# A change to a kernel

A Trainium2 kernel in raw Bass. Each change is traced through the code before it is run; then its result is given, and at the end why.

## The inputs

From the reference program:

~~~python
kernel_name = 'mk_sandwich_d1_jaxref_r8_fc14f4'
~~~

The reference program's inputs, by name, type and shape:

~~~text
L0_attn_hidden_states: float32 [2, 1024, 512]
L0_attn_w_in: float32 [1284, 512]
L0_attn_conv_w: float32 [768, 4]
L0_attn_conv_b: float32 [768]
L0_attn_A_log: float32 [4]
L0_attn_D: float32 [4]
L0_attn_dt_bias: float32 [4]
L0_attn_w_out: float32 [512, 512]
L0_attn_ln1_w: float32 [512]
L0_attn_ln2_w: float32 [512]
L0_attn_gate_w: float32 [1792, 512]
L0_attn_up_w: float32 [1792, 512]
L0_attn_down_w: float32 [512, 1792]
L0_ffn_W_res: float32 [16, 512]
L0_ffn_W_pre: float32 [4, 512]
L0_ffn_W_post: float32 [4, 512]
L0_ffn_H_res_base: float32 [4, 4]
L0_ffn_H_pre_base: float32 [4]
L0_ffn_H_post_base: float32 [4]
L0_ffn_gate: float32 [1]
L0_ffn_W_branch: float32 [128, 128]
~~~

## The kernel

This version passes the check below. Parts that the changes do not touch are left out, as marked.

~~~python
from contextlib import ExitStack
import concourse.bass as bass
from concourse import mybir
F32 = mybir.dt.float32
F32R = mybir.dt.float32r
ACT = mybir.ActivationFunctionType
ALU = mybir.AluOpType
AX = mybir.AxisListType
P = 128
D = 512
KD = D // P
H = 4
INTER = 1792
NJ = INTER // P
TOK = 2048
BATCHES = 2
TA = 256
CA = TA // P
NA = TOK // TA
TB = 512
CB = TB // P
NB = TOK // TB
# ... lines 23 to 26 left out
NLOG = 24
SINK = 50
# ... lines 29 to 31 left out
SHIFT = 80.0
SCALE_UP = 5.5406223843935098e34
# ... lines 34 to 40 stand in the diff
    names = " ".join("bcde"[:len(ap.shape) - 2])
    return ap[bass.ds(m, 1)].rearrange(f"a p {names} -> (a p) {names}") if len(ap.shape) == 3 else \
        ap[bass.ds(m, 1)].squeeze(0)
class Steps:
    def __init__(self, eng, sem, per_tile):
        self.eng, self.sem, self.per_tile, self.k, self.m = eng, sem, per_tile, 0, 0
    def begin(self, m):
        self.m, self.k = m, 0
    def done(self, ins):
        ins.then_inc(self.sem, 1)
        self.k += 1
    def wait(self, back=0):
        self.eng.wait_ge(self.sem, self.m * self.per_tile + (self.k - back))
    def end(self):
        assert self.k == self.per_tile, (self.k, self.per_tile)
def heads(ap):
    return ap.rearrange("p (h q) -> p h q", h=H)
def mamba_mlp_mhc(nc, x, w_in, w_dt, conv_w, conv_b, w_out, gate_w, up_w, down_w, ln_w,
# ... lines 59 to 64 left out
    out_b = out.rearrange("(m t p) d -> m p t d", t=CB, p=P)
    h_scr_b = h_scr.rearrange("(m u) p t d -> m u p t d", u=2)
    h2t_scr_b = h2t_scr.rearrange("(m u) p k q -> m u p k q", u=2)
    with ExitStack() as whole:
        def sem(name):
            return whole.enter_context(nc.semaphore(name))
        def sb(stack, name, shape, dt=F32):
            return stack.enter_context(nc.sbuf_tensor(name, shape, dt))
        ident = sb(whole, "ident", [P, P])
# ... lines 74 to 76 left out
        halfc = sb(whole, "halfc", [P, CB])
        idle = sb(whole, "idle", [P, 1])
        epsc = sb(whole, "epsc", [P, CB])
        epsm = sb(whole, "epsm", [P, CB])
        gate_hi = sb(whole, "gate_hi", [P, NJ, KD * P], F32R)
        gate_lo = sb(whole, "gate_lo", [P, NJ, KD * P], F32R)
        banks = [whole.enter_context(nc.psum_tensor(f"bank{i}", [P, 512], F32)) for i in range(8)]
        with ExitStack() as st:
# ... lines 85 to 203 left out
            with nc.Block() as block:
                @block.sync
                def _(sp):
# ... lines 207 to 214 left out
                    for n, (kind, a, c0, w) in enumerate(pieces):
                        if n >= 2:
                            sp.wait_ge(wlo, n - 1)
                        src = w_in[:, a, c0:c0 + w] if kind == "in" else gate_w[:, a, :]
                        sp.dma_start(w_raw[:, n % 2, 0:w], src).then_inc(wraw_in[n % 2], 16)
                    def load_x(m, q):
                        sp.wait_ge(u_ready, (m - 2) * CA + CA)
                        sp.dma_start(x_t[:, q, :, :], at_tile(x_a, m)).then_inc(x_in[q], 16)
                    def store(m):
                        sp.wait_ge(h2_ready, m * CA + CA)
                        sp.dma_start(at_tile(h_scr, m), h[:, :, :]).then_inc(a_out, 16)
                        sp.wait_ge(h2t_ready, m * 2 + 2)
                        sp.dma_start(at_tile(h2t_scr, m), h2t[:, :, :]).then_inc(a_out, 16)
# ... lines 228 to 334 left out
                def _(act):
# ... lines 336 to 396 left out
                    for n_, (kind, r, c0, w) in enumerate(pieces):
                        act.wait_ge(wraw_in[n_ % 2], 16 * (n_ // 2 + 1))
                        if kind == "in":
                            a.activation(win_hi[:, r, c0:c0 + w], w_raw[:, n_ % 2, 0:w], ACT.Copy,
                                         scale=ln_sb[:, r:r + 1]).then_inc(whi, 1)
                        else:
                            for k in range(KD):
                                ins = a.activation(gate_hi[:, r, k * P:k * P + P],
                                                   w_raw[:, n_ % 2, k * P:k * P + P], ACT.Copy,
                                                   scale=ln_sb[:, KD + k:KD + k + 1])
# ... lines 407 to 451 left out
                def _(dve):
# ... lines 453 to 493 left out
                    def conv(m, q, g):
# ... lines 495 to 499 left out
                        for tap in range(TAPS - 1, -1, -1):
                            for ch in (2 * g, 2 * g + 1):
                                src = xraw[:, ch, tap:tap + TA]
# ... lines 503 to 510 left out
                    def xbc_silu(m, q):
                        dve.wait_ge(xtanh, m + 1)
                        flat = xbc[:, q, :, :].rearrange("p c q -> p (c q)")
# ... lines 514 to 586 left out
                    def state_update(m, q, c):
                        dve.wait_ge(st_done, m * CA + c + 1)
                        dve.wait_ge(cd_ready, m * CA + c + 1)
                        last = q == 1 and c == CA - 1
                        for hh in range(H):
                            ins = v.scalar_tensor_tensor(state[:, hh * P:hh * P + P], state[:, hh * P:hh * P + P],
# ... lines 593 to 613 left out
                    for n_, (kind, r, c0, w) in enumerate(pieces):
# ... lines 615 to 620 left out
                        else:
                            for k in range(KD):
                                ins = v.scalar_tensor_tensor(gate_lo[:, r, k * P:k * P + P],
# ... lines 624 to 628 left out
                        if n_ == PIN - 1:
                            dve.wait_ge(su_a, 3)
                            for k in range(KD):
                                ins = v.scalar_tensor_tensor(wdt_lo[:, k, :], wdt_raw[:, k, :],
# ... lines 633 to 680 left out
                def _(pe):
                    t_ = nc.tensor
# ... lines 683 to 694 left out
                    def in_proj(m, q, g):
# ... lines 696 to 702 left out
                        bank = b_ip[(q + g) % 2]
# ... lines 704 to 802 left out
        with ExitStack() as st:
# ... lines 804 to 809 left out
            hm = sb(st, "hm", [P, CB, D])
            x1 = sb(st, "x1", [P, CB, D])
            xn = sb(st, "xn", [P, CB, D])
# ... lines 813 to 843 stand in the diff
            k_in = sem("b_constants_loaded")
            ur_in = [sem("up_raw_loaded_0"), sem("up_raw_loaded_1")]
# ... lines 846 to 850 left out
            xb_in = sem("x_again_loaded")
            hh_ready = sem("h2_hi_ready")
# ... lines 853 to 860 stand in the diff
            c_step = sem("mhc_vector_steps")
            mom_b = sem("mlp_output_moments_ready")
# ... lines 863 to 867 left out
            xn_ready = sem("streams_ready")
            xt_done = sem("streams_transposed")
            xt_ready = sem("streams_transpose_copied")
            lg_done = sem("logits_done")
            sm_in = sem("softmax_inputs_ready")
            sm_exp = sem("softmax_exps_ready")
            z_in = sem("sinkhorn_inputs_ready")
            z_exp = sem("sinkhorn_exps_ready")
            xp_ready = sem("x_pre_ready")
            xpt_done = sem("x_pre_transposed")
            xpt_ready = sem("x_pre_transpose_copied")
            br_done = sem("branch_product_done")
            mom_f = sem("mix_moments_ready")
# ... lines 881 to 887 stand in the diff
                    def load_h2(m):
                        if not (isinstance(m, int) and m == 0):
                            sp.wait_ge(hl_ready, m * KD)
                        for uu in range(2):
                            sp.dma_start(h2_raw[:, :, uu * TA:uu * TA + TA],
                                         at_tile(h2t_scr_b[:, uu], m)).then_inc(h2_in, 16)
                    def load_hm(m):
                        if not (isinstance(m, int) and m == 0):
                            sp.wait_ge(x1_ready, m * CB)
                        for uu in range(2):
                            sp.dma_start(hm[:, 2 * uu:2 * uu + 2, :], at_tile(h_scr_b[:, uu], m))\
                                .then_inc(hm_in, 16)
                    def load_x(m):
                        if not (isinstance(m, int) and m == 0):
                            sp.wait_ge(fin, m * CB)
                        sp.dma_start(x1[:, :, :], at_tile(x_b, m)).then_inc(xb_in, 16)
# ... lines 904 to 910 stand in the diff
                    for j in range(NJ):
                        if j >= 2:
                            sp.wait_ge(up_l, j - 1)
                        sp.dma_start(up_raw[:, j % 2, :], up_w[:, j, :]).then_inc(ur_in[j % 2], 16)
# ... lines 915 to 928 stand in the diff
                    def out_scale(m):
                        pool.wait_ge(mom_b, m * CB + CB)
                        g.tensor_tensor(bv[:, :], bm[:, :, 1], epsc[:, :], ALU.add).then_inc(lnb, 1)
                        pool.wait_ge(lnb, m * 2 + 1)
                        g.tensor_tensor(br[:, :], bv[:, :], halfc[:, :], ALU.pow).then_inc(lnb, 1)
                    def x1_add(m):
                        pool.wait_ge(xb_in, m * 16 + 16)
                        for t in range(CB):
                            pool.wait_ge(nb_ready, m * CB + t + 1)
                            g.tensor_tensor(x1[:, t, :], x1[:, t, :], hm[:, t, :], ALU.add).then_inc(x1_ready, 1)
                    def x1_scales(m):
# ... lines 940 to 943 left out
                        s.wait()
                        s.done(g.tensor_tensor(br[:, :], bv[:, :], halfc[:, :], ALU.pow))
                        s.wait()
                        s.done(g.tensor_tensor(bq[:, :], br[:, :], br[:, :], ALU.mult))
                        s.wait()
                        s.done(g.tensor_tensor(bq[:, :], bq[:, :], bm[:, :, 1], ALU.mult))
                        s.wait()
                        s.done(g.tensor_tensor(bq[:, :], bq[:, :], epsm[:, :], ALU.add))
# ... lines 952 to 976 stand in the diff
                def _(act):
                    a = nc.scalar
                    for j in range(NJ):
# ... lines 980 to 984 left out
                        if j == 0:
                            a.activation(sg[:, 0:1], rows_sb[:, 16:17], ACT.Exp, scale=-1.0).then_inc(b_su, 1)
# ... lines 987 to 989 left out
                    def h2_high(m):
                        act.wait_ge(h2_in, m * 32 + 32)
# ... lines 992 to 1002 stand in the diff
                        if not (isinstance(m, int) and i == 0):
                            act.wait_ge(lg_done, i)
                        a.copy(tr[:, :], b_tr[:, :]).then_inc(xt_ready, 1)
                    def softmax_exp(m):
                        act.wait_ge(sm_in, m + 1)
                        a.activation(sm[:, :, :], sm[:, :, :], ACT.Exp).then_inc(sm_exp, 1)
                    def sink_exp(m):
                        act.wait_ge(z_in, m + 1)
                        a.activation(ze[:, :, :, :], zl[:, :, :, :], ACT.Exp).then_inc(z_exp, 1)
                        act.wait_ge(z_in, m + 1)
                        a.activation(pm[:, :, :, :], pm[:, :, :, :], ACT.Exp).then_inc(z_exp, 1)
                    def xpre_copy(m, t):
                        i = m * CB + t
                        act.wait_ge(xpt_done, i + 1)
                        if t > 0:
                            act.wait_ge(br_done, i)
# ... lines 1019 to 1037 stand in the diff
                        body(m, True, True, m - 1)
                    body(0, False, True, NB - 1)
                @block.vector
                def _(dve):
                    v = nc.vector
                    PER = CSTEPS
                    for j in range(NJ):
                        dve.wait_ge(up_h, j + 1)
                        for k in range(KD):
                            ins = v.scalar_tensor_tensor(up_lo[:, j, k * P:k * P + P],
# ... lines 1048 to 1066 left out
                    after(v.tensor_scalar(sg[:, 3:4], sg[:, 2:3], -1.0, 1.0, ALU.mult, ALU.add))
                    after(v.memset(eye[:, :, :, :], 0.0))
                    for i in range(4):
                        after(v.tensor_scalar(eye[:, i, :, i], eye[:, i, :, i], sg[:, 3:4], None, ALU.add))
                    def h2_low(m):
                        for k in range(KD):
# ... lines 1073 to 1089 stand in the diff
                        dve.wait_ge(hm_in, m * 32 + 32)
                        for t in range(CB):
                            v.tensor_tensor(hm[:, t, :], b_down[t][:, :], hm[:, t, :], ALU.add)\
                                .then_inc(mo_ready, 1)
                    s = Steps(dve, c_step, PER)
                    def step(ins, wait=True):
                        s.done(ins)
                        if wait:
                            s.wait()
                    def norm_out(m):
                        for t in range(CB):
                            dve.wait_ge(mo_ready, m * CB + t + 1)
                            step(v.bn_stats(b6[:, t, :], hm[:, t, :]), wait=False)
                        s.wait()
                        v.memset(idle[:, :], 0.0)
                        for t in range(CB):
                            v.bn_aggr(bm[:, t, :], b6[:, t, :]).then_inc(mom_b, 1)
                        dve.wait_ge(lnb, m * 2 + 2)
                        for t in range(CB):
                            v.tensor_scalar(hm[:, t, :], hm[:, t, :], bm[:, t, 0:1], br[:, t:t + 1],
                                            ALU.subtract, ALU.mult).then_inc(nb_ready, 1)
# ... lines 1111 to 1122 left out
                    def logits(m):
                        dve.wait_ge(lnx, m * 6 + 6)
                        dve.wait_ge(lg_done, m * CB + CB)
                        for t in range(CB):
                            step(v.scalar_tensor_tensor(lg[:, t, :], b_lg[:, t * NLOG:(t + 1) * NLOG],
                                                        bx[:, t:t + 1], rows_sb[:, 17:17 + NLOG],
                                                        ALU.mult, ALU.add), wait=(t == CB - 1))
                        pp = lg[:, :, 16:24].rearrange("p t (s j) -> p t s j", s=2)
                        sm4 = sm[:, :, :].rearrange("p t (s j) -> p t s j", s=2)
                        mx = smx[:, :, :].rearrange("p t (s o) -> p t s o", o=1)
# ... lines 1133 to 1154 stand in the diff
                        dve.wait_ge(sm_exp, m + 1)
                        step(v.tensor_reduce(smx[:, :, :], sm4, AX.X, ALU.add))
                        step(v.reciprocal(smx[:, :, :], smx[:, :, :]))
# ... lines 1158 to 1222 stand in the diff
                            k = halves[0]
                            if k % 2 == 0:
                                sink_row()
# ... lines 1226 to 1276 stand in the diff
                                n += 1
# ... lines 1278 to 1288 stand in the diff
                            pe.wait_ge(up_l, j + 1)
                        if not (isinstance(m, int) and i == 0):
                            pe.wait_ge(glu_ready, i)
                        product(m, j, b_up, up_hi, up_lo, up_done)
                    def down(m, j):
                        i = m * NJ + j
                        pe.wait_ge(glu_ready, i + 1)
                        if j == 0:
                            if isinstance(m, int) and m == 0:
                                pe.wait_ge(k_in, 16 * (2 + NJ))
                            else:
                                pe.wait_ge(mo_ready, m * CB)
                        for t in range(CB):
# ... lines 1302 to 1342 stand in the diff
                    with pe.Fori(1, NB) as m:
                        body(m, True, True, m - 1, False)
                    body(0, False, True, NB - 1, False)
# ... lines 1346 to 1384 left out
~~~

## The check

Each version is built for the chip and then run in the instruction-level simulator with its race detector on. The run must end, and the outputs must be finite and agree with the reference within bounds. A version can fail by a data race, a semaphore race, a deadlock, NaN or inf, wrong values, a read of memory that it has not written, or a refusal by the build. The simulator fills memory that was never written with NaN and refuses most reads of bytes that still belong to an earlier tile. The race detector takes semaphore waits and drains, with what follows from them, as order. Queue order serves between TensorE's matmuls and transposes, except in the row-tile case below; on another engine it does not order a compute instruction's write after an earlier compute instruction's read, whatever the distance. It also counts as data races, when nothing orders them, two engines on one PSUM bank and 32-partition quadrant, reads included; two matmuls from different row tiles of one tiling mode into one bank and quadrant; and two Pool instructions in which different Q7 cores both read or both write the same 16 partitions, the cores being counted from each operand's start partition. A wait on an engine's compute instruction covers its earlier compute instructions. Most reads of SBUF or PSUM bytes last written under another tensor's name are refused, padding included.

## Change 1, to the kernel above

~~~diff
--- before.py
+++ after.py
@@ -34,7 +34,7 @@
 LN1P_TERMS = 8
 SU_G = 14
 SU_V = 4
-CSTEPS = 2 * CB + (2 * CB + 4) + 6 + 3 * (2 * SINK - 1) + 1 + CB * (3 + 16 + 4 + 1)
+CSTEPS = 2 * CB + (2 * CB + 7) + 3 + 6 + 6 * (2 * SINK - 1) + 3 * CB + 16 * (CB - 1) + CB
 def at_tile(ap, m):
     if isinstance(m, int):
         return ap[m]
@@ -813,31 +813,31 @@
             th = sb(st, "th", [P, TB])
             glu = sb(st, "glu", [P, 2, TB])
             tr = sb(st, "tr", [P, D])
-            mix = sb(st, "mix", [P, 2, D])
+            prod = tr
+            mix = sb(st, "mix", [P, CB, D])
             up_raw = mix
             wlog = sb(st, "wlog", [P, KD, NLOG])
             wbr = sb(st, "wbr", [P, P])
-            xpre = sb(st, "xpre", [P, P])
             sg = sb(st, "sg", [P, 4])
-            eye = sb(st, "eye", [P, 4, CB, 4])
+            eye = sb(st, "eye", [P, 4, 2, 4])
             b6 = sb(st, "b6", [P, CB, 6])
             bm = sb(st, "bm", [P, CB, 2])
             bv = sb(st, "bv", [P, CB])
             br = sb(st, "br", [P, CB])
             bq = sb(st, "bq", [P, CB])
             bx = sb(st, "bx", [P, CB])
-            f6 = sb(st, "f6", [P, 2, 6])
-            fm = sb(st, "fm", [P, 2, 2])
-            fv = sb(st, "fv", [P, 2])
-            fr = sb(st, "fr", [P, 2])
+            f6 = sb(st, "f6", [P, CB, 6])
+            fm = sb(st, "fm", [P, CB, 2])
+            fv = sb(st, "fv", [P, CB])
+            fr = sb(st, "fr", [P, CB])
             lg = sb(st, "lg", [P, CB, NLOG])
             sm = sb(st, "sm", [P, CB, 8])
             smx = sb(st, "smx", [P, CB, 2])
-            zl = sb(st, "zl", [P, 4, CB, 4])
-            ze = sb(st, "ze", [P, 4, CB, 4])
-            pm = sb(st, "pm", [P, 4, CB, 4])
-            rowv = sb(st, "rowv", [P, 4, CB])
-            colv = sb(st, "colv", [P, CB, 4])
+            zl = sb(st, "zl", [P, 2, 4, 2, 4])
+            ze = sb(st, "ze", [P, 2, 4, 2, 4])
+            pm = sb(st, "pm", [P, 2, 4, 2, 4])
+            rowv = sb(st, "rowv", [P, 2, 4, 2])
+            colv = sb(st, "colv", [P, 2, 2, 4])
             b_gate, b_up = banks[0], banks[1]
             b_down = banks[2:6]
             b_tr, b_lg = banks[6], banks[7]
@@ -853,8 +853,7 @@
             hl_ready = sem("h2_lo_ready")
             gate_done = sem("gate_product_done")
             up_done = sem("up_product_done")
-            th_ready = sem("gate_tanh_ready")
-            s1_ready = sem("gate_silu_ready")
+            th_ready = sem("gate_silu_ready")
             glu_ready = sem("glu_ready")
             down_done = sem("down_product_done")
             mo_ready = sem("mlp_output_ready")
@@ -881,7 +880,10 @@
             lnf = sem("mix_scale_ready")
             fin_n = sem("mix_normalized")
             fin = sem("tile_output_ready")
-            b_out = [sem("even_outputs_stored"), sem("odd_outputs_stored")]
+            hres_ready = sem("stream_mixers_ready")
+            ym_ready = sem("branch_share_ready")
+            pool_mix = sem("gpsimd_mixing_steps")
+            b_out = sem("outputs_stored")
             with nc.Block() as block:
                 @block.sync
                 def _(sp):
@@ -904,7 +906,7 @@
                     def store(m):
                         for t in range(CB):
                             sp.wait_ge(fin, m * CB + t + 1)
-                            sp.dma_start(at_tile(out_b[:, :, t], m), mix[:, t % 2, :]).then_inc(b_out[t % 2], 16)
+                            sp.dma_start(at_tile(out_b[:, :, t], m), mix[:, t, :]).then_inc(b_out, 16)
                     load_h2(0)
                     sp.dma_start(wlog[:, :, :], w_logit).then_inc(k_in, 16)
                     sp.dma_start(wbr[:, :], w_branch).then_inc(k_in, 16)
@@ -915,14 +917,17 @@
                         sp.dma_start(down_sb[:, j, :], down_w[:, j, :]).then_inc(k_in, 16)
                     load_hm(0)
                     load_x(0)
-                    with sp.Fori(1, NB) as m:
-                        load_h2(m)
+                    load_h2(1)
+                    with sp.Fori(1, NB - 1) as m:
                         load_hm(m)
+                        load_h2(m + 1)
                         store(m - 1)
                         load_x(m)
+                    load_hm(NB - 1)
+                    store(NB - 2)
+                    load_x(NB - 1)
                     store(NB - 1)
-                    for half in b_out:
-                        sp.wait_ge(half, 16 * TOK // P // 2)
+                    sp.wait_ge(b_out, 16 * TOK // P)
                 @block.gpsimd
                 def _(pool):
                     g = nc.gpsimd
@@ -952,25 +957,43 @@
                         s.wait()
                         s.done(g.tensor_tensor(bx[:, :], bq[:, :], halfc[:, :], ALU.pow))
                         s.end()
+                    def pool_mixing(m):
+                        t = CB - 1
+                        s = Steps(pool, pool_mix, 8)
+                        s.begin(m)
+                        pool.wait_ge(hres_ready, m * 2 + 2)
+                        pool.wait_ge(ym_ready, m * CB + CB)
+                        for jj in range(4):
+                            hcol = pm[:, t // 2, :, t % 2, jj:jj + 1].broadcast_to([P, 4, P])
+                            xj = xn[:, t, jj * P:jj * P + P].rearrange("p (o q) -> p o q", o=1).broadcast_to([P, 4, P])
+                            if jj > 0:
+                                s.wait()
+                            s.done(g.tensor_tensor(heads(prod[:, :]), xj, hcol, ALU.mult))
+                            s.wait()
+                            s.done(g.tensor_tensor(mix[:, t, :], mix[:, t, :], prod[:, :], ALU.add))
+                        s.end()
                     def mix_scale(m, t):
                         i = m * CB + t
                         pool.wait_ge(mom_f, i + 1)
-                        g.tensor_tensor(fv[:, t % 2:t % 2 + 1], fm[:, t % 2, 1:2], epsc[:, 0:1], ALU.add)\
+                        g.tensor_tensor(fv[:, t:t + 1], fm[:, t, 1:2], epsc[:, 0:1], ALU.add)\
                             .then_inc(lnf, 1)
                         pool.wait_ge(lnf, i * 2 + 1)
-                        g.tensor_tensor(fr[:, t % 2:t % 2 + 1], fv[:, t % 2:t % 2 + 1], halfc[:, 0:1], ALU.pow)\
+                        g.tensor_tensor(fr[:, t:t + 1], fv[:, t:t + 1], halfc[:, 0:1], ALU.pow)\
                             .then_inc(lnf, 1)
                     def final_add(m, t):
                         pool.wait_ge(fin_n, m * CB + t + 1)
-                        g.tensor_tensor(mix[:, t % 2, :], mix[:, t % 2, :], x1[:, t, :], ALU.add)\
+                        g.tensor_tensor(mix[:, t, :], mix[:, t, :], x1[:, t, :], ALU.add)\
                             .then_inc(fin, 1)
                     def mhc(m):
                         out_scale(m)
                         x1_add(m)
                         x1_scales(m)
+                        pool_mixing(m)
                         for t in range(CB):
                             mix_scale(m, t)
-                            final_add(m, t)
+                            if t > 0:
+                                final_add(m, t - 1)
+                        final_add(m, CB - 1)
                     with pool.Fori(0, NB) as m:
                         mhc(m)
                 @block.scalar
@@ -992,11 +1015,11 @@
                         act.wait_ge(up_done, m * NJ)
                         for k in range(KD):
                             a.copy(h2_hi[:, k, :], h2_raw[:, k, :]).then_inc(hh_ready, 1)
-                    def gate_tanh(m, j):
+                    def gate_silu(m, j):
                         act.wait_ge(gate_done, m * NJ + j + 1)
                         if not (isinstance(m, int) and m * NJ + j == 0):
                             act.wait_ge(glu_ready, m * NJ + j)
-                        a.activation(th[:, :], b_gate[:, :], ACT.Tanh, scale=0.5).then_inc(th_ready, 1)
+                        a.activation(th[:, :], b_gate[:, :], ACT.Silu).then_inc(th_ready, 1)
                     def tr_copy(m, t):
                         i = m * CB + t
                         act.wait_ge(xt_done, i + 1)
@@ -1019,19 +1042,29 @@
                         else:
                             act.wait_ge(lg_done, i + CB)
                         a.copy(tr[:, 0:P], b_lg[:, 0:P]).then_inc(xpt_ready, 1)
+                    def branch_share(m, t):
+                        i = m * CB + t
+                        act.wait_ge(br_done, i + 1)
+                        for ii in range(4):
+                            ins = a.activation(mix[:, t, ii * P:ii * P + P], b_lg[:, P:2 * P], ACT.Copy,
+                                               scale=sm[:, t, 4 + ii:5 + ii])
+                        ins.then_inc(ym_ready, 1)
                     def body(m, mlp, mhc, c):
                         for j in range(NJ):
+                            if mhc and j == 2:
+                                tr_copy(c, 0)
                             if mlp:
-                                gate_tanh(m, j)
+                                gate_silu(m, j)
                             if mhc:
                                 if j == 2:
-                                    for t in range(CB):
+                                    for t in range(1, CB):
                                         tr_copy(c, t)
                                 if j == 3:
                                     softmax_exp(c)
                                     sink_exp(c)
-                                if j >= 10:
-                                    xpre_copy(c, j - 10)
+                                if 5 <= j < 5 + CB:
+                                    xpre_copy(c, j - 5)
+                                    branch_share(c, j - 5)
                     body(0, True, False, 0)
                     with act.Fori(1, NB) as m:
                         h2_high(m)
@@ -1073,17 +1106,13 @@
                             dve.wait_ge(hh_ready, m * KD + k + 1)
                             v.tensor_tensor(h2_lo[:, k, :], h2_raw[:, k, :], h2_hi[:, k, :].bitcast(F32),
                                             ALU.subtract).then_inc(hl_ready, 1)
-                    def gate_silu(m, j):
-                        dve.wait_ge(th_ready, m * NJ + j + 1)
-                        v.scalar_tensor_tensor(th[:, :], th[:, :], 1.0, b_gate[:, :], ALU.add, ALU.mult)\
-                            .then_inc(s1_ready, 1)
                     def gate_up(m, j):
                         i = m * NJ + j
+                        dve.wait_ge(th_ready, i + 1)
                         dve.wait_ge(up_done, i + 1)
-                        dve.wait_ge(s1_ready, i + 1)
                         if not (isinstance(m, int) and i < 2):
                             dve.wait_ge(down_done, i - 1)
-                        v.scalar_tensor_tensor(glu[:, j % 2, :], th[:, :], 0.5, b_up[:, :], ALU.mult, ALU.mult)\
+                        v.tensor_tensor(glu[:, j % 2, :], th[:, :], b_up[:, :], ALU.mult)\
                             .then_inc(glu_ready, 1)
                     def mlp_out(m):
                         dve.wait_ge(down_done, m * NJ + NJ)
@@ -1133,22 +1162,30 @@
                         step(v.tensor_reduce(smx[:, :, :], pp, AX.X, ALU.max))
                         v.tensor_tensor(sm4, pp, mx.broadcast_to([P, CB, 2, 4]), ALU.subtract).then_inc(sm_in, 1)
                         for t in range(CB):
-                            step(v.tensor_scalar(zl[:, :, t, :], lg[:, t, 0:16].rearrange("p (i j) -> p i j", i=4),
+                            step(v.tensor_scalar(zl[:, t // 2, :, t % 2, :],
+                                                 lg[:, t, 0:16].rearrange("p (i j) -> p i j", i=4),
                                                  10.0, None, ALU.mult), wait=(t == CB - 1))
-                        step(v.tensor_reduce(rowv[:, :, :], zl[:, :, :, :], AX.X, ALU.max))
-                        step(v.tensor_tensor(zl[:, :, :, :], zl[:, :, :, :],
-                                             rowv[:, :, :].rearrange("p i (t o) -> p i t o", o=1)
-                                             .broadcast_to([P, 4, CB, 4]), ALU.subtract))
-                        step(v.tensor_reduce(colv[:, :, :], zl[:, :, :, :].rearrange("p i t j -> p t j i"),
-                                             AX.X, ALU.max))
-                        cb = colv[:, :, :].rearrange("p (o t) j -> p o (t j)", o=1).broadcast_to([P, 4, 4 * CB])
-                        v.scalar_tensor_tensor(pm[:, :, :, :].rearrange("p i t j -> p i (t j)"),
-                                               zl[:, :, :, :].rearrange("p i t j -> p i (t j)"), SHIFT, cb,
-                                               ALU.add, ALU.subtract).then_inc(z_in, 1)
-                    pit = pm[:, :, :, :].rearrange("p i t j -> p (i t) j")
-                    pij = pm[:, :, :, :].rearrange("p i t j -> p i (t j)")
-                    row_b = rowv[:, :, :].rearrange("p i (t o) -> p (i t) o", o=1).broadcast_to([P, 4 * CB, 4])
-                    col_b = colv[:, :, :].rearrange("p (o t) j -> p o (t j)", o=1).broadcast_to([P, 4, 4 * CB])
+                        both(lambda c: v.tensor_reduce(rowv[:, c, :, :], zl[:, c, :, :, :], AX.X, ALU.max))
+                        both(lambda c: v.tensor_tensor(by_row(zl, c), by_row(zl, c), row_b(c), ALU.subtract))
+                        both(lambda c: v.tensor_reduce(colv[:, c, :, :], by_col(zl, c), AX.X, ALU.max))
+                        s.wait()
+                        for c in range(2):
+                            v.scalar_tensor_tensor(flat_i(pm, c), flat_i(zl, c), SHIFT, col_b(c),
+                                                   ALU.add, ALU.subtract).then_inc(z_in, 1)
+                    def flat_i(z, c):
+                        return z[:, c, :, :, :].rearrange("p i t j -> p i (t j)")
+                    def by_row(z, c):
+                        return z[:, c, :, :, :].rearrange("p i t j -> p (i t) j")
+                    def by_col(z, c):
+                        return z[:, c, :, :, :].rearrange("p i t j -> p t j i")
+                    def row_b(c):
+                        return rowv[:, c, :, :].rearrange("p i (t o) -> p (i t) o", o=1).broadcast_to([P, 8, 4])
+                    def col_b(c):
+                        return colv[:, c, :, :].rearrange("p (o t) j -> p o (t j)", o=1).broadcast_to([P, 4, 8])
+                    def both(op):
+                        for c in range(2):
+                            s.wait(1)
+                            s.done(op(c))
                     def softmax_finish(m):
                         sm4 = sm[:, :, :].rearrange("p t (s j) -> p t s j", s=2)
                         mx = smx[:, :, :].rearrange("p t (s o) -> p t s o", o=1)
@@ -1158,65 +1195,67 @@
                         step(v.tensor_tensor(sm4, sm4, mx.broadcast_to([P, CB, 2, 4]), ALU.mult))
                     def sink_first(m):
                         dve.wait_ge(z_exp, m * 2 + 1)
-                        step(v.tensor_reduce(rowv[:, :, :], ze[:, :, :, :], AX.X, ALU.add))
-                        step(v.reciprocal(rowv[:, :, :], rowv[:, :, :]))
+                        both(lambda c: v.tensor_reduce(rowv[:, c, :, :], ze[:, c, :, :, :], AX.X, ALU.add))
+                        both(lambda c: v.reciprocal(rowv[:, c, :, :], rowv[:, c, :, :]))
                         dve.wait_ge(z_exp, m * 2 + 2)
-                        step(v.tensor_tensor(pit, pit, row_b, ALU.mult))
+                        both(lambda c: v.tensor_tensor(by_row(pm, c), by_row(pm, c), row_b(c), ALU.mult))
                     def sink_row():
-                        step(v.tensor_reduce(rowv[:, :, :], pm[:, :, :, :], AX.X, ALU.add))
-                        step(v.reciprocal(rowv[:, :, :], rowv[:, :, :]))
-                        step(v.scalar_tensor_tensor(pit, row_b, SCALE_UP, pit, ALU.mult, ALU.mult))
+                        both(lambda c: v.tensor_reduce(rowv[:, c, :, :], pm[:, c, :, :, :], AX.X, ALU.add))
+                        both(lambda c: v.reciprocal(rowv[:, c, :, :], rowv[:, c, :, :]))
+                        both(lambda c: v.scalar_tensor_tensor(by_row(pm, c), row_b(c), SCALE_UP, by_row(pm, c),
+                                                              ALU.mult, ALU.mult))
                     def sink_col(last=False):
-                        step(v.tensor_reduce(colv[:, :, :], pm[:, :, :, :].rearrange("p i t j -> p t j i"),
-                                             AX.X, ALU.add))
-                        step(v.reciprocal(colv[:, :, :], colv[:, :, :]))
-                        step(v.scalar_tensor_tensor(pij, col_b, 1.0 if last else SCALE_UP, pij,
-                                                    ALU.mult, ALU.mult))
-                    def sink_end():
-                        flat = pm[:, :, :, :].rearrange("p i t j -> p (i t j)")
-                        step(v.scalar_tensor_tensor(flat, flat, sg[:, 2:3],
-                                                    eye[:, :, :, :].rearrange("p i t j -> p (i t j)"),
-                                                    ALU.mult, ALU.add))
-                    def x_pre(m, t):
-                        i = m * CB + t
-                        if not (isinstance(m, int) and i == 0):
-                            dve.wait_ge(xpt_done, i)
-                        for n4 in range(4):
-                            src, wgt = xn[:, t, n4 * P:n4 * P + P], sm[:, t, n4:n4 + 1]
-                            if n4 == 0:
-                                step(v.tensor_scalar(xpre[:, :], src, wgt, None, ALU.mult))
-                            elif n4 < 3:
-                                step(v.scalar_tensor_tensor(xpre[:, :], src, wgt, xpre[:, :], ALU.mult, ALU.add))
-                            else:
-                                v.scalar_tensor_tensor(xpre[:, :], src, wgt, xpre[:, :], ALU.mult, ALU.add)\
-                                    .then_inc(xp_ready, 1)
+                        both(lambda c: v.tensor_reduce(colv[:, c, :, :], by_col(pm, c), AX.X, ALU.add))
+                        both(lambda c: v.reciprocal(colv[:, c, :, :], colv[:, c, :, :]))
+                        both(lambda c: v.scalar_tensor_tensor(flat_i(pm, c), col_b(c), 1.0 if last else SCALE_UP,
+                                                              flat_i(pm, c), ALU.mult, ALU.mult))
+                    def sink_end(m):
+                        s.wait()
+                        for c in range(2):
+                            flat = pm[:, c, :, :, :].rearrange("p i t j -> p (i t j)")
+                            v.scalar_tensor_tensor(flat, flat, sg[:, 2:3],
+                                                   eye[:, :, :, :].rearrange("p i t j -> p (i t j)"),
+                                                   ALU.mult, ALU.add).then_inc(hres_ready, 1)
+                        dve.wait_ge(hres_ready, m * 2 + 2)
+                    def x_pre(m):
+                        if not (isinstance(m, int) and m == 0):
+                            dve.wait_ge(b_out, m * 16 * CB)
+                        for t0 in range(0, CB, 2):
+                            for n4 in range(4):
+                                for t in (t0, t0 + 1):
+                                    src, wgt = xn[:, t, n4 * P:n4 * P + P], sm[:, t, n4:n4 + 1]
+                                    if n4 == 0:
+                                        s.done(v.tensor_scalar(mix[:, t, 0:P], src, wgt, None, ALU.mult))
+                                        continue
+                                    s.wait(1 if n4 < 3 or t == t0 else 0)
+                                    ins = v.scalar_tensor_tensor(mix[:, t, 0:P], src, wgt, mix[:, t, 0:P],
+                                                                 ALU.mult, ALU.add)
+                                    if n4 < 3:
+                                        s.done(ins)
+                                    else:
+                                        ins.then_inc(xp_ready, 1)
+                    def mix_stats(m, t):
+                        step(v.bn_stats(f6[:, t, :], mix[:, t, :]), wait=False)
+                        s.wait()
+                        v.memset(idle[:, :], 0.0)
+                        v.bn_aggr(fm[:, t, :], f6[:, t, :]).then_inc(mom_f, 1)
                     def mixing(m, t):
-                        i = m * CB + t
-                        dve.wait_ge(b_out[t % 2], (m * 2 + t // 2) * 16)
+                        dve.wait_ge(ym_ready, m * CB + t + 1)
                         for jj in range(4):
                             for ii in range(4):
-                                dst = mix[:, t % 2, ii * P:ii * P + P]
-                                src, wgt = xn[:, t, jj * P:jj * P + P], pm[:, ii, t, jj:jj + 1]
-                                if jj == 0:
-                                    step(v.tensor_scalar(dst, src, wgt, None, ALU.mult), wait=False)
-                                else:
+                                dst = mix[:, t, ii * P:ii * P + P]
+                                if jj > 0:
                                     s.wait(3)
-                                    step(v.scalar_tensor_tensor(dst, src, wgt, dst, ALU.mult, ALU.add), wait=False)
-                        dve.wait_ge(br_done, i + 1)
-                        for ii in range(4):
-                            dst = mix[:, t % 2, ii * P:ii * P + P]
-                            s.wait(3)
-                            step(v.scalar_tensor_tensor(dst, b_lg[:, P:2 * P], sm[:, t, 4 + ii:5 + ii], dst,
-                                                        ALU.mult, ALU.add), wait=(ii == 3))
-                        step(v.bn_stats(f6[:, t % 2, :], mix[:, t % 2, :]), wait=False)
-                        s.wait()
-                        v.memset(idle[:, :], 0.0)
-                        v.bn_aggr(fm[:, t % 2, :], f6[:, t % 2, :]).then_inc(mom_f, 1)
+                                step(v.scalar_tensor_tensor(dst, xn[:, t, jj * P:jj * P + P],
+                                                            pm[:, t // 2, ii, t % 2, jj:jj + 1], dst,
+                                                            ALU.mult, ALU.add), wait=False)
+                        s.wait()
+                        mix_stats(m, t)
                     def mix_norm(m, t):
                         i = m * CB + t
                         dve.wait_ge(lnf, i * 2 + 2)
-                        v.tensor_scalar(mix[:, t % 2, :], mix[:, t % 2, :], fm[:, t % 2, 0:1],
-                                        fr[:, t % 2:t % 2 + 1], ALU.subtract, ALU.mult).then_inc(fin_n, 1)
+                        v.tensor_scalar(mix[:, t, :], mix[:, t, :], fm[:, t, 0:1],
+                                        fr[:, t:t + 1], ALU.subtract, ALU.mult).then_inc(fin_n, 1)
                     halves = [0]
                     def sinkhorn(upto):
                         while halves[0] < min(upto, 2 * SINK):
@@ -1226,51 +1265,56 @@
                             else:
                                 sink_col(last=(k == 2 * SINK - 1))
                             halves[0] += 1
+                    PACE = {3: 8, 4: 15, **{j: min(2 * SINK, 15 + 12 * (j - 4) + 1) for j in range(5, 12)}}
                     def body(m, mlp, mhc, c):
                         s.begin(c)
                         for j in range(NJ):
+                            if mhc and j == 0:
+                                norm_out(c)
                             if mlp:
-                                gate_silu(m, j)
+                                gate_up(m, j)
                             if mhc:
                                 if j == 0:
-                                    norm_out(c)
-                                if j == 1:
                                     streams(c)
+                                if j == 2:
+                                    logits(c)
                                 if j == 3:
-                                    logits(c)
-                                if j == 4:
                                     softmax_finish(c)
                                     sink_first(c)
                                     halves[0] = 1
-                                if 4 <= j <= 10:
-                                    sinkhorn(1 + 14 * (j - 4) + 7)
-                            if mlp:
-                                gate_up(m, j)
-                            if mhc:
-                                if 4 <= j <= 10:
-                                    sinkhorn(1 + 14 * (j - 4) + 14)
-                                if j == 10:
+                                if j in PACE:
+                                    sinkhorn(PACE[j])
+                                if j == 4:
+                                    x_pre(c)
+                                if j == 11:
                                     sinkhorn(2 * SINK)
-                                    sink_end()
-                                if j >= 10:
-                                    x_pre(c, j - 10)
-                                    mixing(c, j - 10)
-                                    mix_norm(c, j - 10)
+                                    sink_end(c)
+                                if j == 12:
+                                    mixing(c, 0)
+                                    mixing(c, 1)
+                                if j == 13:
+                                    mixing(c, 2)
+                                    dve.wait_ge(pool_mix, c * 8 + 8)
+                                    mix_stats(c, CB - 1)
+                                    for t in range(CB):
+                                        mix_norm(c, t)
                         if mhc:
                             s.end()
-                        if mlp:
-                            mlp_out(m)
                     body(0, True, False, 0)
                     with dve.Fori(1, NB) as m:
                         h2_low(m)
+                        mlp_out(m - 1)
                         body(m, True, True, m - 1)
+                    mlp_out(NB - 1)
                     body(0, False, True, NB - 1)
                 @block.tensor
                 def _(pe):
                     t_ = nc.tensor
-                    def product(m, j, bank, w_hi, w_lo, signal):
+                    def product(m, j, bank, w_hi, w_lo, signal, fresh=False):
                         n = 0
                         for k in range(KD):
+                            if fresh:
+                                pe.wait_ge(hl_ready, m * KD + k + 1)
                             for wv, hv in ((w_hi, h2_hi), (w_lo, h2_hi), (w_hi, h2_lo)):
                                 ins = t_.matmul(bank[:, :], wv[:, j, k * P:k * P + P], hv[:, k, :],
                                                 start=(n == 0), stop=(n == 3 * KD - 1))
@@ -1278,11 +1322,9 @@
                         ins.then_inc(signal, 1)
                     def gate(m, j):
                         i = m * NJ + j
-                        if j == 0:
-                            pe.wait_ge(hl_ready, m * KD + KD)
                         if not (isinstance(m, int) and i == 0):
-                            pe.wait_ge(s1_ready, i)
-                        product(m, j, b_gate, gate_hi, gate_lo, gate_done)
+                            pe.wait_ge(th_ready, i)
+                        product(m, j, b_gate, gate_hi, gate_lo, gate_done, j == 0)
                     def up(m, j, first):
                         i = m * NJ + j
                         if first:
@@ -1302,41 +1344,60 @@
                             ins = t_.matmul(b_down[t][:, :], glu[:, j % 2, t * P:t * P + P], down_sb[:, j, :],
                                             start=(j == 0), stop=(j == NJ - 1))
                         ins.then_inc(down_done, 1)
-                    def stream_logits(c):
-                        for t in range(CB):
-                            i = c * CB + t
-                            pe.wait_ge(xn_ready, i + 1)
-                            if t > 0:
-                                pe.wait_ge(xt_ready, i)
-                            elif not (isinstance(c, int) and c == 0):
-                                pe.wait_ge(fin_n, i)
-                            for k in range(KD):
-                                ins = t_.transpose(b_tr[:, k * P:k * P + P], xn[:, t, k * P:k * P + P], ident[:, :])
-                            ins.then_inc(xt_done, 1)
-                            pe.wait_ge(xt_ready, i + 1)
-                            for k in range(KD):
-                                ins = t_.matmul(b_lg[:, t * NLOG:(t + 1) * NLOG], tr[:, k * P:k * P + P],
-                                                wlog[:, k, :], start=(k == 0), stop=(k == KD - 1))
-                            ins.then_inc(lg_done, 1)
-                    def branch(c, t):
+                    def stream_transpose(c, t):
+                        i = c * CB + t
+                        pe.wait_ge(xn_ready, i + 1)
+                        if not (isinstance(c, int) and i == 0):
+                            pe.wait_ge(xt_ready, i)
+                        for k in range(KD):
+                            ins = t_.transpose(b_tr[:, k * P:k * P + P], xn[:, t, k * P:k * P + P], ident[:, :])
+                        ins.then_inc(xt_done, 1)
+                    def stream_logits(c, t):
+                        i = c * CB + t
+                        if t == 0 and not (isinstance(c, int) and c == 0):
+                            pe.wait_ge(ym_ready, i)
+                        pe.wait_ge(xt_ready, i + 1)
+                        for k in range(KD):
+                            ins = t_.matmul(b_lg[:, t * NLOG:(t + 1) * NLOG], tr[:, k * P:k * P + P],
+                                            wlog[:, k, :], start=(k == 0), stop=(k == KD - 1))
+                        ins.then_inc(lg_done, 1)
+                    def branch_transpose(c, t):
                         i = c * CB + t
                         pe.wait_ge(xp_ready, i + 1)
-                        pe.wait_ge(fin_n, i) if t > 0 else None
-                        t_.transpose(b_lg[:, 0:P], xpre[:, :], ident[:, :]).then_inc(xpt_done, 1)
-                        pe.wait_ge(xpt_ready, i + 1)
+                        if t > 0:
+                            pe.wait_ge(ym_ready, i)
+                        t_.transpose(b_lg[:, 0:P], mix[:, t, 0:P], ident[:, :]).then_inc(xpt_done, 1)
+                    def branch(c, t):
+                        pe.wait_ge(xpt_ready, c * CB + t + 1)
                         t_.matmul(b_lg[:, P:2 * P], tr[:, 0:P], wbr[:, :], start=True, stop=True)\
                             .then_inc(br_done, 1)
                     def body(m, mlp, mhc, c, first):
                         for j in range(NJ):
+                            if mhc and j == 2:
+                                stream_transpose(c, 0)
                             if mlp:
                                 gate(m, j)
+                            if mhc:
+                                if j == 2:
+                                    stream_logits(c, 0)
+                                    stream_transpose(c, 1)
+                                if j == 3:
+                                    stream_logits(c, 3)
+                                if 5 <= j < 5 + CB:
+                                    branch_transpose(c, j - 5)
+                            if mlp:
                                 up(m, j, first)
-                                if j > 0:
-                                    down(m, j - 1)
+                            if mhc:
+                                if j == 2:
+                                    stream_logits(c, 1)
+                                    stream_transpose(c, 2)
+                                if 5 <= j < 5 + CB:
+                                    branch(c, j - 5)
+                            if mlp and j > 0:
+                                down(m, j - 1)
                             if mhc and j == 2:
-                                stream_logits(c)
-                            if mhc and j >= 10:
-                                branch(c, j - 10)
+                                stream_logits(c, 2)
+                                stream_transpose(c, 3)
                         if mlp:
                             down(m, NJ - 1)
                     body(0, True, False, 0, True)
~~~

### Trace

**Step 1. Hunks in order.**
- `CSTEPS`: new total for `c_step`.
- Buffers: `prod = tr`; `mix` has 4 rows; `xpre` is gone; `zl`, `ze`, `pm` become `[P,2,4,2,4]`; `rowv`, `colv`, `eye`, `f6`, `fm`, `fv`, `fr` are reshaped.
- Semaphores: `s1_ready` dropped; `hres_ready`, `ym_ready`, `pool_mix` added; `b_out` becomes a single semaphore.
- SP: stores read `mix[:, t]`; `load_h2` runs one tile ahead.
- Pool: new `pool_mixing` for t=3; `final_add` is delayed by one t.
- ACT: Silu into `th`; new `branch_share`; `xpre_copy` moves to j=5..8. `softmax_exp` and `sink_exp` are in no hunk.
- DVE: `gate_up` is one multiply; the Sinkhorn work is split in two chunks by `both`; `x_pre` writes `mix`; `mixing` accumulates on ACT's share; `mlp_out` moves.
- PE: transposes, logits and branch are spread between products; bank 7 (`b_lg`) waits on `ym_ready`.

**Step 2. Does `CSTEPS` match?** CB=4.
- `norm_out` gives 4 and `streams` (left out) must give 4 by the old total, so 2*CB.
- `logits`: 4 + 1 + 4 + three `both` of 2 = 15 = 2*CB+7.
- `softmax_finish` 3, `sink_first` 6, 99 halves of 6.
- `x_pre` 3 per t, `mixing` 16 for three t, `mix_stats` 4.

These are exactly the terms of the new line, so `assert self.k == self.per_tile` holds.

**Step 3. Space.** Visible growth is 4096 B for `mix` less 512 B for `xpre`. The declarations of the h2, up and down buffers are left out. If they have the sizes their uses suggest, the sum is near 212,300 to 212,500 B, against about 208 KiB usable. Exact closure is impossible from the printed lines, and nothing printed exceeds the limit.

**Step 4. Is `both` ordered within DVE?** It does `s.wait(1)` and then `s.done(op(c))`. For c=0 the only uncovered step is the preceding stage's c=1. For c=1 it is this stage's c=0. Neither touches the other chunk's `pm`, `rowv` or `colv`. Each chunk therefore sees its own earlier write completed. `sink_end` and the tail of `logits` use a full `s.wait()`. In order.

**Step 5. Who consumes `z_in`?** The producer is now:
`for c in range(2): v.scalar_tensor_tensor(flat_i(pm, c), ... ).then_inc(z_in, 1)`.
That is two increments per tile, where the old code made one over all of `pm`. The consumer lies between the hunks and is unchanged: `act.wait_ge(z_in, m + 1)`, Exp of `zl` into `ze`, `act.wait_ge(z_in, m + 1)` again, then `a.activation(pm[:, :, :, :], pm[:, :, :, :], ACT.Exp)`. This Exp covers both chunks, since `pm` has five dimensions and the last one defaults to its full range.

Tile 0: `z_in` goes 0→1 when chunk 0 of `pm` is written and 1→2 when chunk 1 is. ACT's two waits both ask for 1. The Exp of `zl` is safe here, because `s.wait()` before the loop completes every `zl` write. The Exp of `pm` reads and rewrites `pm[:, 1]`, which DVE writes in the instruction carrying the second increment. Is there another path that orders them? `softmax_exp` waits `sm_in >= 1`, which is incremented before any `zl` work. `z_exp` runs the other way, from ACT to DVE. The later `act.wait_ge(xpt_done, ...)` comes after the access. Nothing closes this: a write in DVE and a read plus write in ACT on `pm[:, 1]` are unordered.

Tile 1: both waits ask for 2, which tile 0 already reached. ACT needs only `sm_in >= 2`, and that is signalled before `zl` is scaled. The Exp of `zl` can then run while DVE rewrites `zl`, and the Exp of `pm` before this tile's values exist.

Tile 3: the waits ask for 4, already reached at the end of tile 1. The gap widens.

**Step 6. Could this be a semaphore race instead?** All `z_in` increments come from DVE, in its own order, and nothing clears it. The wait is well defined but too small. The fault lies on the memory.

**Step 7. Remaining semaphores.** `hres_ready` gets 2 per tile and its waits ask `m * 2 + 2`. `ym_ready` gets 4 per tile; Pool asks `m * CB + CB`, DVE `m * CB + t + 1`, PE `i`. `pool_mix` gets 8 and DVE asks `c * 8 + 8`. `b_out` gets 64 per tile, and `x_pre` asks `m * 16 * CB`, the full count of all earlier stores, so no partial DMA count can satisfy it. All agree.

**Step 8. `tr` as Pool's `prod`.** PE's last read of `tr` precedes `br_done`, then `ym_ready`, on which Pool waits for all four. The next `tr_copy` follows `xt_done`, behind `xn_ready`, and DVE issues `streams` only after its `pool_mix` wait. Ordered.

**Step 9. Bank 7.** ACT reads `b_lg` in `branch_share` and signals `ym_ready`; PE's next `branch_transpose` waits `ym_ready, i`. The next tile's first logits also wait `ym_ready, i`. DVE's logits reads precede `xp_ready`. No bank conflict there. For bank 0, `gate` waits `th_ready, i`, now the only reader's signal.

**Step 10. Is there a hang before the race?** At j=2, PE does transpose 0, gate, logits 0, transpose 1, up, logits 1, transpose 2, down, logits 2, transpose 3. ACT copies tile 0 of `tr` before its Silu and the rest after it, each behind `lg_done, i`. DVE's `logits` waits for four `lg_done`; the fourth comes after gate 3, which needs only `th_ready` 3 of this tile. SP's `load_hm(1)` needs tile 0's `x1_ready`, reached in the first loop trip. No cycle appears, so tile 0's `sink_exp` is reached.

**Step 11. Operands.** Pool's new tensors are all SBUF. `tensor_tensor` of `th` with `b_up` has one PSUM input. `branch_share` reads PSUM and writes fp32 SBUF. Legal.

**Step 12. Weighing.** The unordered access to `pm[:, 1]` exists on every schedule, from the first tile with mixing work. Wrong values or stale exponentials in later tiles would follow, but the race is met first. The unproven space total ranks below it. The forecast is a data race between ACT's Exp of `pm` and DVE's second-chunk write.

Verdict before the run: it fails with a data race (chance of passing: 4 in 100).

### Result

The version failed with a data race.

~~~text
RaceCondition: Single-core race (core 0)
READ(pm) without proper synchronization with prior op WRITE(pm) which is DVE instruction #1001, but this READ is only synchronized with DVE instructions through #1000.
Prior Instruction I-3853 : DVE TensorScalarPtr out=[dt.float32@pm_set+32:[[64, 128], [1, 32]]] in=[dt.float32@zl_set+32:[[64, 128], [1, 32]], 80, dt.float32@colv_set+8:[[16, 128], [0, 4], [1, 8]]] op0=AluOpType.add reverse0=False op1=AluOpType.subtract reverse1=False apply_transpose=False is_tensor_scalar_addr=False is_scalar_tensor_tensor=True is_tensor_tensor_scan=False negate_second_output=False  update:S[sinkhorn_inputs_ready]++1
Current Instruction I-3395 : ACT Activation wait:S[sinkhorn_inputs_ready]>=R[Activation_Activation___fori_3329_i_snap_3332] out=[dt.float32@pm_set:[[64, 128], [1, 64]]] in=[dt.float32@pm_set:[[64, 128], [1, 64]], 0, 1, 0] func=ActivationFunctionType.Exp  update:S[sinkhorn_exps_ready]++1
~~~

## Trying a fix

Step 5 of the trace found this fault. The write is DVE instruction #1001, I-3853, at `pm_set+32`, which is `pm[:, 1]`; the reader is ACT's Exp I-3395 over all 64 elements, synchronized only through #1000. `sink_exp` must count two `z_in` increments per tile.

~~~diff
--- before.py
+++ after.py
@@ -1031,7 +1031,7 @@
                         a.activation(sm[:, :, :], sm[:, :, :], ACT.Exp).then_inc(sm_exp, 1)
                     def sink_exp(m):
-                        act.wait_ge(z_in, m + 1)
+                        act.wait_ge(z_in, m * 2 + 1)
                         a.activation(ze[:, :, :, :], zl[:, :, :, :], ACT.Exp).then_inc(z_exp, 1)
-                        act.wait_ge(z_in, m + 1)
+                        act.wait_ge(z_in, m * 2 + 2)
                         a.activation(pm[:, :, :, :], pm[:, :, :, :], ACT.Exp).then_inc(z_exp, 1)
                     def xpre_copy(m, t):
~~~

The first wait follows chunk 0 of this tile, before which DVE's `s.wait()` completed every `zl` write. The second covers both `pm` writes. Both increments precede DVE's `z_exp` waits, so no cycle is added, and no step count or buffer grows. The remaining risk is a fault in the reshaped buffers or the interleaved PE work that the early stop hid; the printed waits for `tr`, `mix` and bank 7 agree, so passing is likely. Chance of passing: 88 in 100.

The patched version passed the check.

The patch cures the fault: the check passed with both waits in `sink_exp` counting this tile's `z_in` increments; it was not run on a chip. It gives up no part of the change, and the first wait, at `m * 2 + 1`, still lets the Exp of `zl` overlap chunk 1's write of `pm`. The two changed waits were tested together, so the run proves neither alone. No other wait on `z_in` is printed.

## Why change 1 failed

The rule comes from the message: a wait orders only what had completed by the count it asks for. Before the change one instruction wrote all of `pm` with the tile's single increment, so `m + 1` was the full count and protected both Exps.

A chip would be harmed. The Trainium skill's page "Trainium Architecture — The Big Picture" says that engines run in parallel and meet only through semaphores. From tile 1 the stale count lets ACT run ahead of DVE's values; the numbers that would result were not run.

The trace in hindsight. Step 5 decided it, and its counts for tiles 0, 1 and 3 recount correctly.

Step 3 is false in "Visible growth is 4096 B for `mix` less 512 B for `xpre`": `eye` also shrinks by 128 B and `f6`, `fm`, `fv`, `fr` add 80 B, so the net is 3536 B. Its sum "near 212,300 to 212,500 B" was a guess on left-out declarations. The version was built and run, which settles that it fits.

Step 2 took `streams` as 4 steps, and step 8 took it as the source of `xn_ready`; its body is left out, though the diff prints its call at `j == 0`. The build passing the assert settles the first. The patched version, which differs from the failing one in the two waits alone, supports steps 7 to 11 in the simulator.

To carry over. When a change splits one signalling instruction into several, recount every wait on that semaphore, including those outside the diff, for the first tile and a later one: here the total per tile doubled while `m + 1` stayed.
